# A change to a kernel

A Trainium2 kernel in raw Bass. Each change is traced through the code before it is run; then its result is given, and at the end why.

## The inputs

The reference program's inputs, by name, type and shape:

~~~text
L0_attn_x: float32 [4, 256, 256]
L0_attn_Wq: float32 [256, 256]
L0_attn_Wkv_down: float32 [64, 256]
L0_attn_Wk_up: float32 [256, 64]
L0_attn_Wv_up: float32 [256, 64]
L0_attn_Wo: float32 [256, 256]
L0_ffn_w_fc: float32 [1024, 256]
L0_ffn_w_proj: float32 [256, 1024]
~~~

## The kernel

This version passes the check below. Parts that the changes do not touch are left out, as marked.

~~~python
import concourse.bass as bass
from concourse import mybir
from contextlib import ExitStack
B, T, C, L, H, F = 4, 256, 256, 64, 16, 1024
HD = C // H
P = 128
WINDOW, SINK = 64, 4
TT_ = T // P
CC = C // P
FC = F // P
# ... lines 11 to 17 stand in the diff
NORM = 2.0 ** 8
KV_SCALE = 2.0 ** -6
LEAST = 2.0 ** -32
def layer_kernel(nc, x, wq, wkv, wku, wvu, wo, wfc, wproj, c_idf, c_idh, c_idb, c_mask0, c_mask1,
                 c_msink, c_bias, c_mov, c_rowlo, c_gmask, c_vsmask, c_vsones, out):
    fp32 = mybir.dt.float32
    bf16, fp16 = mybir.dt.bfloat16, mybir.dt.float16
# ... lines 25 to 28 left out
    with ctx:
        def sb(name, shape, dt):
            return ctx.enter_context(nc.sbuf_tensor(name, shape, dt))
        def sem(name):
            return ctx.enter_context(nc.semaphore(name))
        def flat(t):
            return t.rearrange("p a n -> p (a n)")
        idf = sb("idf", [P, P], fp32)
        idh = sb("idh", [P, P], fp16)
        idb = sb("idb", [P, P], bf16)
        mask0 = sb("mask0", [P, P], bf16)
        mask1 = sb("mask1", [P, T - BLK], bf16)
        msink = sb("msink", [P, H * SINK], bf16)
        bias = sb("bias", [BIAS_ROWS, 2 * H + 1, P], bf16)
# ... lines 43 to 49 stand in the diff
        wkv_r = sb("wkv_r", [L, C], fp32)
        wku_r = sb("wku_r", [P, CC, 2, L], fp32)
        wvu_r = sb("wvu_r", [P, CC, 2, L], fp32)
# ... lines 53 to 57 left out
        wkT = sb("wkT", [P, 2, H, 2, HD], fp16)
        wvT = sb("wvT", [P, 2, C], fp16)
# ... lines 60 to 82 left out
        un = sb("un", [P, 2], fp32)
# ... lines 84 to 96 left out
        lat = sb("lat", [P, T], fp16)
        latS = sb("latS", [P, H, SINK], fp16)
        qh = sb("qh", [P, NT * T], fp16)
        Q = sb("Q", [P, NT, T], fp16)
        KH = sb("KH", [P, NT, T], fp16)
# ... lines 102 to 124 stand in the diff
        att = sb("att", [P, TT_, C], fp32)
        ffn = sb("ffn", [P, TT_, C], fp32)
# ... lines 127 to 136 left out
        ring = [ctx.enter_context(nc.psum_tensor(f"ring{i}", [P, 2, 512], fp32)) for i in range(3)]
        aux = ctx.enter_context(nc.psum_tensor("aux", [P, 512], fp32))
        acc = ctx.enter_context(nc.psum_tensor("acc", [P, 512], fp32))
        ps_wq, ps_wkv = ring[0][:, 0, :], ring[0][:, 1, 0:CC * L]
        ps_wo, ps_wku, ps_wvu = ring[1][:, 0, :], ring[1][:, 1, 0:C], ring[1][:, 1, C:2 * C]
        def stage(name, per):
            return sem(name), per
        ld_id = sem("ld_id"); ld_const = sem("ld_const"); ld_wf = sem("ld_wf"); ld_wp = sem("ld_wp")
# ... lines 145 to 151 stand in the diff
        w_abs = sem("w_abs"); w_tot = sem("w_tot"); means = sem("means"); w_thr = sem("w_thr"); w_neg = sem("w_neg"); w_tern = sem("w_tern")
        dve_pro = sem("dve_pro")
        tr_x = stage("tr_x", 1); mm_lat = stage("mm_lat", 1); mm_q = stage("mm_q", 1)
        mm_k = stage("mm_k", 1); mm_v = stage("mm_v", 1)
# ... lines 156 to 169 stand in the diff
        att_ok = stage("att_ok", 1); xa_ok = stage("xa_ok", 1); o_ok = stage("o_ok", 1)
        def wait(eng, st, b, k=None):
            s, per = st
            v = b * per + (per if k is None else k)
            if v > 0:
                eng.wait_ge(s, v)
        x_v = x.rearrange("b (i p) c -> b p i c", p=P)
        out_v = out.rearrange("b (i p) c -> b p i c", p=P)
        def back_first(b):
# ... lines 179 to 185 stand in the diff
            return ([("f_q", f, 0, [(q_ok, f, 1)]), ("f_k", f, 0, [(kl_ok, f, 1)]), ("f_v", f, 0, [(v_ok, f, 1), (vs_ok, f, 1)])]
                    + [("f_p1", f, r, [(red1, f, r + 1)] + ([(red1s, f, 1)] if r == 5 else [])) for r in range(6)])
        ORDER = front_rows(0) + front_rest(0)
        for b in range(B):
# ... lines 190 to 194 left out
        def slot(name, b, i=0):
            return ring[(AT[(name, b, i)] + 2) % 3]
        block = ctx.enter_context(nc.Block())
        @block.sync
        def _(sp):
            sp.dma_start(idf[:], c_idf).then_inc(ld_id, 16)
            sp.dma_start(xin[:], x_v[0]).then_inc(ld_x[0], 16)
            for d in range(2):
                sp.dma_start(wku_r[:, :, d, :], wku.rearrange("(c p) k -> p c k", p=P)).then_inc(ld_w[2], 16)
# ... lines 204 to 210 stand in the diff
                sp.dma_start(view, src).then_inc(ld_const, 16)
            for b in range(B):
                wait(sp, xa_ok, b - 1)
                sp.dma_start(xres[:], x_v[b]).then_inc(ld_res[0], 16)
                wait(sp, o_ok, b)
                sp.dma_start(out_v[b], ob[:]).then_inc(st_out[0], 16)
            wait(sp, st_out, B - 1)
# ... lines 218 to 225 stand in the diff
                nc.gpsimd.tensor_tensor(rsq[:], sq[:], neghalf[:], ALU.pow).then_inc(rsqs, 1)
                pool.wait_ge(rsqs, 1)
                nc.gpsimd.tensor_tensor(root[:], sq[:], rsq[:], ALU.mult).then_inc(roots, 1)
            def row_factors(n):
# ... lines 230 to 234 left out
                nc.gpsimd.tensor_tensor(vr[:], mv1[:, :, 1], rs1[:], ALU.mult).then_inc(row2[0], 1)
                wait(pool, row2, n, 1)
                nc.gpsimd.tensor_tensor(vn[:], vr[:], rs1[:], ALU.mult).then_inc(row2[0], 1)
# ... lines 238 to 242 left out
            def first_scale(f):
# ... lines 244 to 246 left out
                nc.gpsimd.tensor_scalar(a1[:], rs2[:, f % 2, :], gam[:, 0:1], None, ALU.mult).then_inc(a1_ok[0], 1)
            def second_scale(b):
                wait(pool, varh, b)
                nc.gpsimd.tensor_scalar(veh[:], mvh[:, :, 1], FFN_EPS, None, ALU.add).then_inc(row_h[0], 1)
                wait(pool, row_h, b, 1)
                nc.gpsimd.tensor_tensor(rsh[:], veh[:], neghalf[:, 0:TT_], ALU.pow).then_inc(row_h[0], 1)
# ... lines 253 to 276 stand in the diff
                nc.gpsimd.tensor_tensor(xff[:], ffn[:], xres[:], ALU.add).then_inc(xa_ok[0], 1)
            def result(b):
# ... lines 279 to 283 left out
            norms()
            row_factors(1)
# ... lines 286 to 304 stand in the diff
        @block.scalar
        def _(act):
# ... lines 307 to 310 left out
            for n, w in enumerate((wq_r, wkv_r, wku_r, wvu_r, wo_r)):
                act.wait_ge(ld_w[n], 32 if n in (2, 3) else 16)
                if n == 0:
                    act.wait_ge(memsets, N_SET)
# ... lines 315 to 320 left out
            def first_weights():
                act.wait_ge(scales, 1)
                act.wait_ge(w_tr, 2)
                nc.scalar.activation(wkvT[:, 0], ps_wkv.rearrange("p (c l) -> p c l", c=CC).unsqueeze(2).to_broadcast([P, CC, 2, L]), ACT.Copy, scale=sc[:, 1:2]).then_inc(w_ev, 1)
                for c in range(CC):
                    nc.scalar.activation(wqT[:, 0, c, :, :, :], ps_wq[:, c * C:(c + 1) * C].rearrange("p (h e) -> p h e", h=H).unsqueeze(2).to_broadcast([P, H, 2, HD]),
                                         ACT.Copy, scale=sc[:, 0:1]).then_inc(w_ev, 1)
                act.wait_ge(w_tr, 3)
                nc.scalar.activation(woT[:, 0], ps_wo.rearrange("p (c k) -> p c k", c=CC), ACT.Copy, scale=sc[:, 4:5]).then_inc(w_ev, 1)
            def up_weights():
                nc.scalar.activation(wkT[:, 0], ps_wku.rearrange("p (h e) -> p h e", h=H).unsqueeze(2).to_broadcast([P, H, 2, HD]),
                                     ACT.Copy, scale=sc[:, 2:3]).then_inc(w_ev, 1)
                nc.scalar.activation(wvT[:, 0], ps_wvu, ACT.Copy, scale=sc[:, 3:4]).then_inc(w_ev, 1)
# ... lines 334 to 339 left out
            def weights_transposed():
                for c, src in enumerate((acc[:], aux[:])):
                    act.wait_ge(w_tr, 4 + c)
                    nc.scalar.activation(fcT[:, c, :], src.bitcast(fp16), ACT.Copy).then_inc(w_ev, 1)
                for j, src in enumerate((acc[:], aux[:])):
                    act.wait_ge(w_tr, 6 + j)
                    nc.scalar.activation(prT[:, 4 * j:4 * j + 4, :], src.bitcast(fp16).rearrange("p (k c) -> p k c", k=4),
                                         ACT.Copy).then_inc(w_ev, 1)
            def hidden(b, i):
# ... lines 349 to 353 left out
                nc.scalar.activation(gl[:, i, :], flat(slot("fc", b, i)), ACT.Gelu, scale=a1[:, i:i + 1]).then_inc(gelu[0], 1)
            def rows_high(f):
# ... lines 356 to 358 left out
                nc.scalar.activation(xhT[:], slot("f_tr", f)[:, 0, :].rearrange("p (c t) -> p c t", c=CC), ACT.Copy).then_inc(xh_ok[0], 1)
            def hidden_high(b, i):
# ... lines 361 to 363 left out
                nc.scalar.activation(gh[:, i].rearrange("p k n -> p (k n)"), flat(slot("t2T", b, i)),
                                     ACT.Copy, scale=gam_r[:, 0:1]).then_inc(gh_ok[0], 1)
# ... lines 366 to 383 stand in the diff
                nc.scalar.activation(lat[:], aux[:, 0:T], ACT.Copy).then_inc(lath_ok[0], 1)
                nc.scalar.activation(latS[:], aux[:, 0:SINK].unsqueeze(1).to_broadcast([P, H, SINK]),
                                     ACT.Copy).then_inc(lath_ok[0], 1)
            def queries_high(f):
                wait(act, mm_q, f)
                wait(act, q_ok, f - 1)
                nc.scalar.activation(qh[:], flat(slot("f_q", f)), ACT.Copy).then_inc(qh_ok[0], 1)
            def keys_high(f):
# ... lines 392 to 406 stand in the diff
                if i == 0:
                    wait(act, xa_ok, b - 1)
                nc.scalar.activation(ffn[:, i, :], acc[:, i * C:(i + 1) * C], ACT.Copy, scale=a2[:, i:i + 1]).then_inc(ffn_ok[0], 1)
            def attended(b):
                wait(act, mm_wo, b)
                wait(act, o_ok, b - 1)
                nc.scalar.activation(att[:], aux[:].rearrange("p (i c) -> p i c", i=TT_), ACT.Copy, scale=un[:, 1:2]).then_inc(att_ok[0], 1)
# ... lines 414 to 416 left out
            up_weights()
            latents_high(0)
# ... lines 419 to 425 stand in the diff
                if b + 2 < B:
                    next_rows(b + 2)
# ... lines 428 to 434 left out
                exponentials(b, 0)
                if more:
# ... lines 437 to 451 stand in the diff
            pro = [0]
            def did_pro(ins):
# ... lines 454 to 457 left out
            def squared_norms():
                dve.wait_ge(w_sqtot, 1)
                nc.vector.tensor_scalar(sq[:], acc[:, 0:10].rearrange("p (a c) -> p a c", a=5)[:, :, 0], LEAST, None, ALU.max).then_inc(bounds, 1)
            def scale_factors():
                dve.wait_ge(roots, 1)
                nc.vector.tensor_scalar(sc[:], rsq[:], NORM, None, ALU.mult).then_inc(scales, 1)
# ... lines 464 to 466 left out
                nc.vector.tensor_scalar(un[:], rr[:], root[:, 1:2], 1.0 / (NORM * KV_SCALE), ALU.mult, ALU.mult).then_inc(undo, 1)
            def weight_low_halves(up):
                def low(ev, k, lo, src, hi):
                    dve.wait_ge(w_ev, ev)
                    nc.vector.scalar_tensor_tensor(out=lo, in0=src, scalar=sc[0:src.shape[0], k:k + 1], in1=hi,
                                                   op0=ALU.mult, op1=ALU.subtract).then_inc(w_lo, 1)
                if not up:
                    dve.wait_ge(scales, 1)
                    for d in range(2):
                        low(1, 1, wkvT[:, 1, :, d, :], ps_wkv.rearrange("p (c l) -> p c l", c=CC), wkvT[:, 0, :, d, :])
                    for c in range(CC):
# ... lines 478 to 487 stand in the diff
                settle_pro()
                nc.vector.tensor_scalar(gam[:], gsum[:], 1.0 / (F * C), None, ALU.mult).then_inc(means, 1)
                did_pro(nc.vector.tensor_scalar(thr[:], gsum[:], 1.0 / (F * C), FFN_EPS, ALU.mult, ALU.add))
                did_pro(nc.vector.tensor_scalar(gam_c[:], gsum[:, 0:1], 1.0 / (F * C), LEAST ** 3, ALU.mult, ALU.max))
                settle_pro()
                nc.vector.tensor_scalar(nthr[:], thr[:], -0.5, None, ALU.mult).then_inc(w_thr, 1)
                nc.vector.tensor_scalar(pthr[:], thr[:], 0.5, None, ALU.mult).then_inc(w_thr, 1)
                dve.wait_ge(means, 1)
                nc.vector.reciprocal(gam_r[:], gam_c[:]).then_inc(means, 1)
                nc.vector.tensor_scalar(gam2[:], gam[:, 0:1], gam[:, 1:2], None, ALU.mult).then_inc(means, 1)
# ... lines 498 to 501 left out
            def first_ternary():
# ... lines 503 to 505 left out
                nc.vector.scalar_tensor_tensor(out=tern[:, 0], in0=flat(wfc_r), scalar=pthr[:, 0:1], in1=neg_t[:, 0],
                                               op0=ALU.is_gt, op1=ALU.subtract).then_inc(w_tern, 1)
            def second_ternary():
# ... lines 509 to 516 left out
                for c in range(CC):
                    nc.vector.tensor_scalar(tern[:, 1, c * F:(c + 1) * F], neg_t[:, 0, c * F:(c + 1) * F], tmean[:, c:c + 1], None,
                                            ALU.subtract).then_inc(w_tern, 1)
# ... lines 520 to 527 left out
            def row_norm(n):
# ... lines 529 to 531 left out
                for i in range(TT_):
                    nc.vector.tensor_scalar(xn[:, i, :], xin[:, i, :], mv1[:, i, 0:1], rs1[:, i:i + 1],
                                            ALU.subtract, ALU.mult).then_inc(xn_ok[0], 1)
            def rows_low(f):
                wait(dve, xh_ok, f)
                nc.vector.tensor_tensor(xlT[:], slot("f_tr", f)[:, 0, :].rearrange("p (c t) -> p c t", c=CC), xhT[:], ALU.subtract).then_inc(xl_ok[0], 1)
            def latents_low(f):
                wait(dve, lath_ok, f)
                nc.vector.tensor_tensor(lat[L:P], aux[L:P, 0:T], lat[L:P], ALU.subtract).then_inc(latl_ok[0], 1)
                nc.vector.tensor_tensor(latS[L:P], aux[L:P, 0:SINK].unsqueeze(1).to_broadcast([L, H, SINK]), latS[L:P], ALU.subtract).then_inc(latl_ok[0], 1)
            def queries(f):
                wait(dve, qh_ok, f)
                nc.vector.scalar_tensor_tensor(out=flat(Q), in0=qh[:], scalar=rowlo[:, 0:1], in1=flat(slot("f_q", f)),
                                               op0=ALU.mult, op1=ALU.add).then_inc(q_ok[0], 1)
            def keys_low(f):
                wait(dve, kh_ok, f)
                nc.vector.scalar_tensor_tensor(out=flat(KL), in0=flat(slot("f_k", f)), scalar=KV_SCALE,
                                               in1=flat(KH), op0=ALU.mult, op1=ALU.subtract).then_inc(kl_ok[0], 1)
                wait(dve, kl_ok, f)
                for d, s in ((BDH, KH), (BDL, KL)):
                    o = flat(d).rearrange("p (t n) -> p t n", t=NT)
# ... lines 553 to 566 stand in the diff
                if r < 2:
                    nc.vector.tensor_reduce(out=mx[:, 0, 8 * r:8 * r + 8], in_=src[:].rearrange("p a (t k) -> p (a t) k", t=NT),
                                            axis=AX.X, op=ALU.max).then_inc(red1[0], 1)
                else:
                    gp, tp = divmod(r - 2, 2)
# ... lines 572 to 574 left out
            def row_maxima(f):
# ... lines 576 to 579 left out
                nc.vector.tensor_tensor(flat(mm), flat(mx), flat(smx), ALU.max).then_inc(mm_ok[0], 1)
                wait(dve, mm_ok, f)
                wait(dve, mT, f - 1)
                nc.vector.tensor_scalar(mhl[:, :, 0, :], mm[:], -1.0, None, ALU.mult).then_inc(m_ok[0], 1)
                wait(dve, m_ok, f, 1)
                nc.vector.scalar_tensor_tensor(out=mhl[:, :, 1, :], in0=mm[:], scalar=-1.0, in1=mhl[:, :, 0, :],
                                               op0=ALU.mult, op1=ALU.subtract).then_inc(m_ok[0], 1)
            def maxima_moved(b):
                wait(dve, mT, b)
                wait(dve, s2, b - 1)
                nc.vector.tensor_copy(mov[BLK:BLK + 2 * H, :], aux[BLK:BLK + 2 * H, 0:T // 2].bitcast(bf16)).then_inc(mT_ok[0], 1)
            def hidden_stats(b, i):
# ... lines 592 to 597 left out
                nc.vector.bn_aggr(mvh[:, i, :], flat(sth[:, i])).then_inc(varh[0], 1)
            def hidden_low(b, i):
# ... lines 600 to 617 stand in the diff
                wait(dve, st_out, b - 1)
                nc.vector.scalar_tensor_tensor(out=ob[:], in0=aux[:].rearrange("p (i c) -> p i c", i=TT_), scalar=un[:, 1:2],
                                               in1=xff[:], op0=ALU.mult, op1=ALU.add).then_inc(o_ok[0], 1)
# ... lines 621 to 632 left out
            dve.wait_ge(ld_const, N_CONST)
            dve.wait_ge(memsets, N_SET)
# ... lines 635 to 641 stand in the diff
                maxima(0, r)
            row_maxima(0)
            for b in range(B):
                more = b + 1 < B
# ... lines 646 to 654 left out
                if more:
                    latents_low(b + 1)
                if b + 2 < B:
# ... lines 658 to 670 stand in the diff
                    row_maxima(b + 1)
                else:
                    last_result(b)
        @block.tensor
# ... lines 675 to 681 stand in the diff
                taken[0] += 1
                assert ORDER[n][:3] == (name, b, i), (ORDER[n][:3], name, b, i)
                if n >= 3:
                    for st, at, k in ORDER[n - 3][3]:
                        wait(pe, st, at, k)
                return ring[(n + 2) % 3]
            def weights_in():
# ... lines 689 to 708 left out
                nc.tensor.matmul(acc[:, 0:10], ones[:], flat(wsq), start=True, stop=True).then_inc(w_sqtot, 1)
            def weight_totals():
                pe.wait_ge(w_abs, FC + 1)
                pe.wait_ge(bounds, 1)
                nc.tensor.matmul(acc[:, 0:2 * FC], ones[:], flat(wsum), start=True, stop=True).then_inc(w_tot, 1)
            def first_ternary():
                pe.wait_ge(w_tern, 1)
                pe.wait_ge(means, 1)
                wait(pe, latl_ok, 0)
# ... lines 718 to 738 left out
            def latents(f):
# ... lines 740 to 743 left out
                wait(pe, exs, f - 1)
# ... lines 745 to 749 left out
            def q_products(f):
# ... lines 751 to 753 left out
                for t in range(NT):
                    for n, (x_half, w_half) in enumerate(HALVES):
                        for c in range(CC):
                            last = nc.tensor.matmul(s[:, t // 2, (t % 2) * T:(t % 2 + 1) * T],
                                                    wqT[:, w_half, c, G * t:G * t + G].rearrange("p h d e -> p (h d e)"), (xhT, xlT)[x_half][:, c, :],
                                                    start=(n == 0 and c == 0), stop=(n == 2 and c == CC - 1), skip_group_check=True)
                last.then_inc(mm_q[0], 1)
            def k_products(f):
                wait(pe, lath_ok, f)
# ... lines 763 to 784 stand in the diff
                nc.tensor.matmul(o[:, 0:H * SINK], idb[:], msink[:], start=True, stop=False, skip_group_check=True)
                for i in range(TT_):
                    for t in range(NT):
                        last = nc.tensor.matmul(o[:, i * H * SINK:(i + 1) * H * SINK], Q[:, t, i * P:(i + 1) * P], BDH[:, t, 0:H * SINK],
                                                start=False, stop=(t == NT - 1), skip_group_check=True)
                return last
            def window_maxima(f, r):
                if r == 0:
                    if f == 0:
                        pe.wait_ge(ld_const, N_CONST)
                    wait(pe, q_ok, f)
                    wait(pe, kh_ok, f)
                s = take("f_p1", f, r)
                q0, k0, heads, mask = (0, 0, range(NT), mask0) if r < 2 else (P, BLK, range(2 * (r % 2), 2 * (r % 2) + 2), mask1)
                n, gp = mask.shape[1], (r if r < 2 else (r - 2) // 2)
                for a in range(2):
                    nc.tensor.matmul(s[:, a, 0:n * len(heads)].rearrange("p (t k) -> p t k", t=len(heads)), idb[:],
                                     mask[:].unsqueeze(1).to_broadcast([P, len(heads), n]), start=True, stop=False, skip_group_check=True)
                for j, t in enumerate(heads):
                    for a in range(2):
                        g = 32 * (2 * gp + a)
                        last = nc.tensor.matmul(s[:, a, n * j:n * j + n], Q[g:g + 32, t, q0:q0 + P], KH[g:g + 32, t, k0:k0 + n],
                                                start=False, stop=True, skip_group_check=True)
                if r == 5:
                    last = sink_maxima(f, s[:, 0, 512 - TT_ * H * SINK:512])
                last.then_inc(s1[0], 1)
# ... lines 811 to 819 left out
            def maxima_transposed(b):
# ... lines 821 to 824 left out
                for i in range(TT_):
                    last = nc.tensor.transpose(aux[BLK:BLK + 2 * H, 0:T // 2].bitcast(bf16)[:, i * P:(i + 1) * P],
                                               mhl[:, i].rearrange("p a h -> p (a h)"), idb[:])
                last.then_inc(mT[0], 1)
# ... lines 829 to 842 stand in the diff
                        hm = NT * (2 * gp + a) + 2 * tp + j
                        nc.tensor.matmul(s[:, a, T * j:T * j + BLK], bias[:, hm, :], mov[:, 0:BLK],
                                         start=(j == 0), stop=False, skip_group_check=True)
                        nc.tensor.matmul(s[:, a, T * j + BLK:T * j + T], bias[:, H + hm, :], mov[:, BLK:T],
# ... lines 847 to 855 left out
                last.then_inc(s2[0], 1)
# ... lines 857 to 862 left out
            def second_product(b, i):
                wait(pe, glo_ok, b, i + 1)
                if i == 0:
                    wait(pe, y_ok, b - 1)
                    if b == 0:
                        pe.wait_ge(w_ev, N_EV + 4)
                for k in range(FC):
                    for src in (gh, glo):
# ... lines 871 to 909 stand in the diff
                for j in range(TT_):
                    for n, (y_half, w_half) in enumerate(HALVES):
                        for c in range(CC):
                            last = nc.tensor.matmul(aux[:, j * C:(j + 1) * C], (yhT, ylT)[y_half][:, c, j * P:(j + 1) * P], woT[:, w_half, c, :],
                                                    start=(n == 0 and c == 0), stop=(n == 2 and c == CC - 1), skip_group_check=True)
                last.then_inc(mm_wo[0], 1)
# ... lines 916 to 928 left out
            for b in range(B):
                more = b + 1 < B
# ... lines 931 to 944 left out
                second_product(b, 1)
# ... lines 946 to 962 stand in the diff
                        window_maxima(b + 1, r)
def shape_constants():
    import numpy as np
# ... lines 966 to 978 left out
    bias = np.zeros((BIAS_ROWS, 2 * H + 1, P), np.float32)
# ... lines 980 to 989 left out
    mov = np.zeros((BIAS_ROWS, T), np.float32)
    mov[0:BLK] = np.tile(np.eye(BLK), (1, T // BLK))
    mov[BLK + 2 * H:] = (sink != 0).T
    k["c_mov"] = bf16_bits(mov)
    p = np.arange(P)
    k["c_rowlo"] = -((p % 32) >= HD).astype(np.float32)[:, None]
# ... lines 996 to 1004 stand in the diff
def kernel(**inputs):
    import numpy as np
# ... lines 1007 to 1018 left out
~~~

## The check

Each version is built for the chip and then run in the instruction-level simulator with its race detector on. The run must end, and the outputs must be finite and agree with the reference within bounds. A version can fail by a data race, a semaphore race, a deadlock, NaN or inf, wrong values, a read of memory that it has not written, or a refusal by the build. The simulator fills memory that was never written with NaN and refuses most reads of bytes that still belong to an earlier tile.

## Change 1, to the kernel above

~~~diff
--- before.py
+++ after.py
@@ -11,7 +11,6 @@
 G = 4
 NT = H // G
 BLK = 64
-VW = HD + 1
 LN_EPS, FFN_EPS = 1e-5, 1e-6
 BIAS_ROWS = BLK + 2 * H + SINK
 MASKED = -(2.0 ** 100)
@@ -43,7 +42,7 @@
         mov = sb("mov", [BIAS_ROWS, T], bf16)
         rowlo = sb("rowlo", [P, 1], fp32)
         gmask = sb("gmask", [P, G], fp32)
-        vsmask = sb("vsmask", [H * SINK, H], fp32)
+        vsmask = sb("vsmask", [2 * H * SINK, H // 2], fp32)
         ones = sb("ones", [P, P], fp32)
         neghalf = sb("neghalf", [P, 5], fp32)
         wq_r = sb("wq_r", [P, CC, C], fp32)
@@ -102,23 +101,18 @@
         KL = sb("KL", [P, NT, T], fp16)
         BDH = sb("BDH", [P, NT, P], fp16)
         BDL = sb("BDL", [P, NT, P], fp16)
-        VH = sb("VH", [P, 3, H, VW], fp16)
-        VL = sb("VL", [P, 3, H, VW], fp16)
-        vs32 = sb("vs32", [H * SINK, H, HD], fp32)
-        VSH = sb("VSH", [H * SINK, H, VW], fp16)
-        VSL = sb("VSL", [H * SINK, H, VW], fp16)
+        V = sb("V", [P, 3, H // 2, 3, HD], fp32)
+        pair_ones = sb("pair_ones", [P, 3, HD], fp32)
+        vs = sb("vs", [2 * H * SINK, H // 2, HD], fp32)
+        vsones = sb("vsones", [2 * H * SINK, H // 2, HD], fp32)
         mx = sb("mx", [P, TT_, H], fp32)
         smx = sb("smx", [P, TT_, H], fp32)
         mm = sb("mm", [P, TT_, H], fp32)
         mhl = sb("mhl", [P, TT_, 2, H], bf16)
-        E32 = sb("E32", [P, 4, 2, 2 * T], fp32)
-        EH = sb("EH", [P, G, NT, T], fp16)
-        EL = sb("EL", [P, G, NT, T], fp16)
-        ES32 = sb("ES32", [H * SINK, T], fp32)
-        ESH = sb("ESH", [H * SINK, T], fp16)
-        ESL = sb("ESL", [H * SINK, T], fp16)
-        rden = sb("rden", [P, TT_, H], fp32)
-        y = sb("y", [P, TT_, C], fp32)
+        E = sb("E", [P, G, NT, T], fp32)
+        ES = sb("ES", [2 * H * SINK, T], fp32)
+        rden = sb("rden", [P, CC, T], fp32)
+        y = sb("y", [P, CC, T], fp32)
         yhT = sb("yhT", [P, CC, T], fp16)
         ylT = sb("ylT", [P, CC, T], fp16)
         xres = sb("xres", [P, TT_, C], fp32)
@@ -145,7 +139,7 @@
         ld_w = [sem(f"ld_w{n}") for n in ("q", "kv", "ku", "vu", "o")]
         ld_x = stage("ld_x", 16); ld_res = stage("ld_res", 16); st_out = stage("st_out", 16)
         memsets = sem("memsets")
-        N_SET = 8
+        N_SET = 10
         N_CONST = 16 * 11
         w_tr = sem("w_tr"); w_ev = sem("w_ev"); w_lo = sem("w_lo"); w_sq = sem("w_sq"); w_sqtot = sem("w_sqtot")
         bounds = sem("bounds"); rsqs = sem("rsqs"); roots = sem("roots"); scales = sem("scales"); undo = sem("undo")
@@ -156,14 +150,14 @@
         xh_ok = stage("xh_ok", 1); xl_ok = stage("xl_ok", 1)
         lath_ok = stage("lath_ok", 2); latl_ok = stage("latl_ok", 2); qh_ok = stage("qh_ok", 1); q_ok = stage("q_ok", 1)
         kh_ok = stage("kh_ok", 1); kl_ok = stage("kl_ok", 1); bd_ok = stage("bd_ok", 2)
-        vh_ok = stage("vh_ok", 1); v_ok = stage("v_ok", 1); vs_ok = stage("vs_ok", 3)
+        v_ok = stage("v_ok", 1); vs_ok = stage("vs_ok", 1)
         st1_ok = stage("st1_ok", TT_); var1 = stage("var1", TT_); ve1_ok = stage("ve1_ok", 1); rstd1 = stage("rstd1", 1); xn_ok = stage("xn_ok", TT_)
         row2 = stage("row2", 4); a1_ok = stage("a1_ok", 1)
         s1 = stage("s1", 6); red1 = stage("red1", 6); red1s = stage("red1s", 1)
         mm_ok = stage("mm_ok", 1); m_ok = stage("m_ok", 2); mT = stage("mT", 1); mT_ok = stage("mT_ok", 1)
-        s2 = stage("s2", 4); s2s = stage("s2s", 1); ex = stage("ex", 4); exh = stage("exh", 4); el_ok = stage("el_ok", 4); exs = stage("exs", 2); els = stage("els", 1)
-        pv = stage("pv", TT_); rden_ok = stage("rden_ok", TT_); y_ok = stage("y_ok", TT_); tr_y = stage("tr_y", 1)
-        yh_ok = stage("yh_ok", 1); yl_ok = stage("yl_ok", 1); mm_wo = stage("mm_wo", 1)
+        s2 = stage("s2", 4); s2s = stage("s2s", 1); ex = stage("ex", 4); exs = stage("exs", 1)
+        pv = stage("pv", CC); rden_ok = stage("rden_ok", CC); y_ok = stage("y_ok", CC)
+        yh_ok = stage("yh_ok", CC); yl_ok = stage("yl_ok", CC); mm_wo = stage("mm_wo", 1)
         fc = stage("fc", TT_); gelu = stage("gelu", TT_); tr_h = stage("tr_h", TT_); gh_ok = stage("gh_ok", TT_); glo_ok = stage("glo_ok", TT_)
         sth_ok = stage("sth_ok", 2 * TT_); varh = stage("varh", TT_); row_h = stage("row_h", 2); a2_ok = stage("a2_ok", 1)
         pr = stage("pr", TT_); ffn_ok = stage("ffn_ok", TT_)
@@ -179,7 +173,7 @@
             return ([("fc", b, i, [(gelu, b, i + 1)]) for i in range(TT_)])
         def back_mid(b):
             return ([("t2T", b, i, [(glo_ok, b, i + 1)]) for i in range(TT_)]
-                    + [("p2", b, r, [(exh, b, r + 1)]) for r in range(4)])
+                    + [("p2", b, r, [(ex, b, r + 1)]) for r in range(4)])
         def front_rows(f):
             return [("f_tr", f, 0, [(xl_ok, f, 1)])]
         def front_rest(f):
@@ -204,7 +198,7 @@
             sp.dma_start(wo_r[:], wo.rearrange("(c p) k -> p c k", p=P)).then_inc(ld_w[4], 16)
             sp.dma_start(wfc_r[:], wfc.rearrange("(c p) k -> p c k", p=P)).then_inc(ld_wf, 16)
             sp.dma_start(wpr_r[:], wproj.rearrange("(c p) k -> p c k", p=P)).then_inc(ld_wp, 16)
-            for dst, src in ((rowlo, c_rowlo), (gmask, c_gmask), (vsmask, c_vsmask), (idh, c_idh), (VSH, c_vsones),
+            for dst, src in ((rowlo, c_rowlo), (gmask, c_gmask), (vsmask, c_vsmask), (idh, c_idh), (vsones, c_vsones),
                              (idb, c_idb), (mask0, c_mask0), (mask1, c_mask1), (msink, c_msink), (mov, c_mov),
                              (bias, c_bias)):
                 view = dst[:].bitcast(mybir.dt.uint16) if dst.dtype == bf16 else dst[:]
@@ -218,8 +212,10 @@
         @block.gpsimd
         def _(pool):
             for n, (dst, v) in enumerate(((neghalf, -0.5), (wsq, 0.0), (ones, 1.0), (BDH, 0.0), (BDL, 0.0),
-                                          (VH, 1.0), (VL, 0.0), (VSL, 0.0))):
+                                          (V, 0.0))):
                 nc.gpsimd.memset(dst[:], v).then_inc(memsets, 1)
+            for part, v in ((wkT[:, 1], 0.0), (wvT[:, 1], 0.0), (pair_ones[:, 0:3:2], 1.0), (pair_ones[:, 1], 0.0)):
+                nc.gpsimd.memset(part, v).then_inc(memsets, 1)
             pool.wait_ge(memsets, N_SET)
             def norms():
                 pool.wait_ge(bounds, 1)
@@ -253,24 +249,6 @@
                 wait(pool, row_h, b, 2)
                 wait(pool, ffn_ok, b - 1)
                 nc.gpsimd.tensor_scalar(a2[:], rsh[:], gam2[:, 0:1], None, ALU.mult).then_inc(a2_ok[0], 1)
-            def low_half(b, r):
-                gp, tp = divmod(r, 2)
-                wait(pool, ex, b, r + 1)
-                wait(pool, exh, b, r + 1)
-                if r == 0:
-                    wait(pool, pv, b - 1)
-                at = (slice(None), slice(2 * gp, 2 * gp + 2), slice(2 * tp, 2 * tp + 2))
-                nc.gpsimd.tensor_tensor(EL[at].rearrange("p g t q -> p g (t q)"), E32[:, r],
-                                        EH[at].rearrange("p g t q -> p g (t q)"), ALU.subtract).then_inc(el_ok[0], 1)
-            def sink_low(b):
-                wait(pool, exs, b)
-                nc.gpsimd.tensor_tensor(ESL[:], ES32[:], ESH[:], ALU.subtract).then_inc(els[0], 1)
-            def sink_values(f):
-                wait(pool, pv, f - 1)
-                wait(pool, vs_ok, f, 1)
-                nc.gpsimd.tensor_copy(VSH[:, :, 0:HD], vs32[:]).then_inc(vs_ok[0], 1)
-                wait(pool, vs_ok, f, 2)
-                nc.gpsimd.tensor_tensor(VSL[:, :, 0:HD], vs32[:], VSH[:, :, 0:HD], ALU.subtract).then_inc(vs_ok[0], 1)
             def residual(b):
                 wait(pool, ffn_ok, b)
                 wait(pool, ld_res, b)
@@ -286,19 +264,12 @@
             first_scale(0)
             pool.wait_ge(w_thr, 2)
             nc.gpsimd.tensor_scalar(neg_t[:, 1], flat(wpr_r), nthr[:, 1:2], None, ALU.is_lt).then_inc(w_neg, 1)
-            pool.wait_ge(ld_const, N_CONST)
-            sink_values(0)
             for b in range(B):
                 second_scale(b)
-                low_half(b, 0)
                 if b + 2 < B:
                     row_factors(b + 2)
-                for r in range(1, 4):
-                    low_half(b, r)
-                sink_low(b)
                 if b + 1 < B:
                     first_scale(b + 1)
-                    sink_values(b + 1)
                 residual(b)
                 if b + 1 < B:
                     result(b)
@@ -366,18 +337,14 @@
             def sink_exponentials(b):
                 wait(act, s2s, b)
                 wait(act, pv, b - 1)
-                wait(act, els, b - 1)
-                for e in (ES32, ESH):
-                    nc.scalar.activation(e[:], aux[0:H * SINK, 0:T], ACT.Exp, scale=un[0:H * SINK, 0:1]).then_inc(exs[0], 1)
+                nc.scalar.activation(ES[:], aux[:, 0:T], ACT.Exp, scale=un[:, 0:1]).then_inc(exs[0], 1)
             def exponentials(b, r):
-                gp, tp = divmod(r, 2)
-                at = (slice(None), slice(2 * gp, 2 * gp + 2), slice(2 * tp, 2 * tp + 2))
-                src = slot("p2", b, r)
+                tp, gp = divmod(r, 2)
                 wait(act, s2, b, r + 1)
                 if r == 0:
-                    wait(act, el_ok, b - 1)
-                nc.scalar.activation(E32[:, r], src[:], ACT.Exp, scale=un[:, 0:1]).then_inc(ex[0], 1)
-                nc.scalar.activation(EH[at].rearrange("p g t q -> p g (t q)"), src[:], ACT.Exp, scale=un[:, 0:1]).then_inc(exh[0], 1)
+                    wait(act, pv, b - 1)
+                nc.scalar.activation(E[:, 2 * gp:2 * gp + 2, 2 * tp:2 * tp + 2, :].rearrange("p g t q -> p g (t q)"), slot("p2", b, r)[:],
+                                     ACT.Exp, scale=un[:, 0:1]).then_inc(ex[0], 1)
             def latents_high(f):
                 wait(act, mm_lat, f)
                 wait(act, mm_v, f - 1)
@@ -392,15 +359,16 @@
                 wait(act, mm_k, f)
                 wait(act, s2, f - 1)
                 nc.scalar.activation(flat(KH), flat(slot("f_k", f)), ACT.Copy, scale=KV_SCALE).then_inc(kh_ok[0], 1)
-            def values_high(f):
+            def values_moved(f):
                 wait(act, mm_v, f)
                 wait(act, pv, f - 1)
-                nc.scalar.activation(VH[:, :, :, 0:HD], flat(slot("f_v", f))[:, 0:3 * C]
-                                     .rearrange("p (j h d) -> p j h d", j=3, h=H), ACT.Copy, scale=KV_SCALE).then_inc(vh_ok[0], 1)
-            def transposed_high(b):
-                wait(act, tr_y, b)
-                wait(act, mm_wo, b - 1)
-                nc.scalar.activation(yhT[:], aux[:].rearrange("p (c t) -> p c t", c=CC), ACT.Copy).then_inc(yh_ok[0], 1)
+                nc.scalar.activation(V[:].rearrange("p j m s d -> p (j m) s d")[:, :, 0:3:2, :], flat(slot("f_v", f))[:, 0:3 * C]
+                                     .rearrange("p (m s d) -> p m s d", s=2, d=HD), ACT.Copy, scale=KV_SCALE).then_inc(v_ok[0], 1)
+            def attended_high(b, c):
+                wait(act, y_ok, b, c + 1)
+                if c == 0:
+                    wait(act, mm_wo, b - 1)
+                nc.scalar.activation(yhT[:, c, :], y[:, c, :], ACT.Copy).then_inc(yh_ok[0], 1)
             def ffn_scaled(b, i):
                 wait(act, pr, b)
                 wait(act, a2_ok, b)
@@ -419,7 +387,7 @@
             weight_magnitudes()
             queries_high(0)
             keys_high(0)
-            values_high(0)
+            values_moved(0)
             weights_transposed()
             for b in range(B):
                 more = b + 1 < B
@@ -437,15 +405,17 @@
                     latents_high(b + 1)
                 exponentials(b, 1)
                 exponentials(b, 2)
-                exponentials(b, 3)
                 ffn_scaled(b, 0)
                 ffn_scaled(b, 1)
+                exponentials(b, 3)
                 if more:
                     queries_high(b + 1)
+                attended_high(b, 0)
+                if more:
                     keys_high(b + 1)
-                    values_high(b + 1)
-                transposed_high(b)
-                if more:
+                attended_high(b, 1)
+                if more:
+                    values_moved(b + 1)
                     attended(b)
         @block.vector
         def _(dve):
@@ -478,10 +448,11 @@
                         for d in range(2):
                             low(3, 0, wqT[:, 1, c, :, d, :], ps_wq[:, c * C:(c + 1) * C].rearrange("p (h e) -> p h e", h=H), wqT[:, 0, c, :, d, :])
                 else:
+                    dve.wait_ge(memsets, N_SET)
                     low(4, 4, woT[:, 1], ps_wo.rearrange("p (c k) -> p c k", c=CC), woT[:, 0])
                     for d in range(2):
-                        low(6, 2, wkT[:, 1, :, d, :], ps_wku.rearrange("p (h e) -> p h e", h=H), wkT[:, 0, :, d, :])
-                    low(6, 3, wvT[:, 1], ps_wvu, wvT[:, 0])
+                        low(6, 2, wkT[0:L, 1, :, d, :], ps_wku[0:L].rearrange("p (h e) -> p h e", h=H), wkT[0:L, 0, :, d, :])
+                    low(6, 3, wvT[0:L, 1], ps_wvu[0:L], wvT[0:L, 0])
             def weight_means():
                 dve.wait_ge(w_tot, 1)
                 did_pro(nc.vector.tensor_reduce(out=gsum[:], in_=acc[:, 0:2 * FC].rearrange("p (a c) -> p a c", a=2), axis=AX.X, op=ALU.add))
@@ -553,14 +524,11 @@
                     o = bass.AP(o.tensor, o.offset, [o.ap[0], [P + SINK, NT], [NT * SINK, G], [1, SINK]])
                     nc.vector.tensor_tensor(o, s[:, :, 0:SINK].unsqueeze(2).to_broadcast([P, NT, G, SINK]),
                                             gmask[:].unsqueeze(1).unsqueeze(3).to_broadcast([P, NT, G, SINK]), ALU.mult).then_inc(bd_ok[0], 1)
-            def values_low(f):
-                wait(dve, vh_ok, f)
-                nc.vector.scalar_tensor_tensor(out=VL[:, :, :, 0:HD], in0=flat(slot("f_v", f))[:, 0:3 * C]
-                                               .rearrange("p (j h d) -> p j h d", j=3, h=H), scalar=KV_SCALE, in1=VH[:, :, :, 0:HD],
-                                               op0=ALU.mult, op1=ALU.subtract).then_inc(v_ok[0], 1)
-                wait(dve, vs_ok, f - 1)
-                nc.vector.scalar_tensor_tensor(out=vs32[:], in0=slot("f_v", f)[0:H * SINK, 1, C:2 * C].rearrange("p (h d) -> p h d", h=H), scalar=KV_SCALE,
-                                               in1=vsmask[:].unsqueeze(2).to_broadcast([H * SINK, H, HD]), op0=ALU.mult, op1=ALU.mult).then_inc(vs_ok[0], 1)
+            def sink_values(f):
+                wait(dve, v_ok, f)
+                wait(dve, pv, f - 1)
+                nc.vector.scalar_tensor_tensor(out=vs[:], in0=slot("f_v", f)[:, 1, C:C + P].rearrange("p (h d) -> p h d", d=HD), scalar=KV_SCALE,
+                                               in1=vsmask[:].unsqueeze(2).to_broadcast([P, H // 2, HD]), op0=ALU.mult, op1=ALU.mult).then_inc(vs_ok[0], 1)
             def maxima(f, r):
                 wait(dve, s1, f, r + 1)
                 src = slot("f_p1", f, r)
@@ -600,18 +568,20 @@
                 wait(dve, gh_ok, b, i + 1)
                 nc.vector.scalar_tensor_tensor(out=glo[:, i].rearrange("p k n -> p (k n)"), in0=flat(slot("t2T", b, i)), scalar=gam_r[:, 0:1],
                                                in1=gh[:, i].rearrange("p k n -> p (k n)"), op0=ALU.mult, op1=ALU.subtract).then_inc(glo_ok[0], 1)
-            def normalised(b, i):
-                wait(dve, pv, b, i + 1)
-                o = (acc if i == 0 else aux)[:, 0:H * VW].rearrange("p (h d) -> p h d", h=H)
-                nc.vector.reciprocal(rden[:, i, :], o[:, :, HD]).then_inc(rden_ok[0], 1)
-                wait(dve, rden_ok, b, i + 1)
-                if i == 0:
-                    wait(dve, tr_y, b - 1)
-                nc.vector.tensor_tensor(y[:, i, :].rearrange("p (h d) -> p h d", h=H), o[:, :, 0:HD],
-                                        rden[:, i, :].unsqueeze(2).to_broadcast([P, H, HD]), ALU.mult).then_inc(y_ok[0], 1)
-            def transposed_low(b):
-                wait(dve, yh_ok, b)
-                nc.vector.tensor_tensor(ylT[:], aux[:].rearrange("p (c t) -> p c t", c=CC), yhT[:], ALU.subtract).then_inc(yl_ok[0], 1)
+            def normalised(b, c):
+                wait(dve, pv, b, c + 1)
+                o = (acc, aux)[c]
+                nc.vector.reciprocal(rden[:, c, :], o[:, T:2 * T]).then_inc(rden_ok[0], 1)
+                wait(dve, rden_ok, b, c + 1)
+                if c == 0:
+                    wait(dve, yl_ok, b - 1)
+                    wait(dve, yh_ok, b - 1)
+                nc.vector.tensor_tensor(y[:, c, :], o[:, 0:T], rden[:, c, :], ALU.mult).then_inc(y_ok[0], 1)
+            def attended_low(b, c):
+                wait(dve, yh_ok, b, c + 1)
+                if c == 0:
+                    wait(dve, mm_wo, b - 1)
+                nc.vector.tensor_tensor(ylT[:, c, :], y[:, c, :], yhT[:, c, :], ALU.subtract).then_inc(yl_ok[0], 1)
             def last_result(b):
                 wait(dve, mm_wo, b)
                 wait(dve, xa_ok, b)
@@ -635,7 +605,7 @@
             queries(0)
             keys_low(0)
             first_ternary()
-            values_low(0)
+            sink_values(0)
             for r in range(6):
                 if r == 3:
                     second_ternary()
@@ -658,13 +628,15 @@
                     row_norm(b + 2)
                 if more:
                     queries(b + 1)
+                normalised(b, 0)
+                if more:
                     keys_low(b + 1)
-                    values_low(b + 1)
-                normalised(b, 0)
+                attended_low(b, 0)
                 normalised(b, 1)
                 if more:
+                    sink_values(b + 1)
                     maxima(b + 1, 0)
-                transposed_low(b)
+                attended_low(b, 1)
                 if more:
                     for r in range(1, 6):
                         maxima(b + 1, r)
@@ -675,7 +647,6 @@
         def _(pe):
             N_EV, N_LO = 6, 10
             HALVES = ((0, 0), (0, 1), (1, 0))
-            STACKED = ((0, P), (1, L))
             taken = [0]
             def take(name, b, i=0):
                 n = taken[0]
@@ -763,22 +734,24 @@
                 wait(pe, latl_ok, f)
                 if f == 0:
                     pe.wait_ge(w_lo, N_LO)
+                    pe.wait_ge(memsets, N_SET)
                 s = take("f_k", f)
                 for t in range(NT):
-                    for w_half, deep in STACKED:
+                    for w_half in range(2):
                         last = nc.tensor.matmul(s[:, t // 2, (t % 2) * T:(t % 2 + 1) * T],
-                                                wkT[0:deep, w_half, G * t:G * t + G].rearrange("p h d e -> p (h d e)"), lat[0:deep],
+                                                wkT[:, w_half, G * t:G * t + G].rearrange("p h d e -> p (h d e)"), lat[:],
                                                 start=(w_half == 0), stop=(w_half == 1), skip_group_check=True)
                 last.then_inc(mm_k[0], 1)
             def v_products(f):
                 s = take("f_v", f)
                 for j in range(3):
-                    for w_half, deep in STACKED:
-                        last = nc.tensor.matmul(s[:, j // 2, (j % 2) * C:(j % 2 + 1) * C], lat[0:deep, BLK * j:BLK * j + P],
-                                                wvT[0:deep, w_half], start=(w_half == 0), stop=(w_half == 1), skip_group_check=True)
-                for w_half, deep in STACKED:
-                    last = nc.tensor.matmul(s[0:H * SINK, 1, C:2 * C], latS[0:deep].rearrange("p h s -> p (h s)"), wvT[0:deep, w_half],
-                                            start=(w_half == 0), stop=(w_half == 1), skip_group_check=True)
+                    for w_half in range(2):
+                        last = nc.tensor.matmul(s[:, j // 2, (j % 2) * C:(j % 2 + 1) * C], lat[:, BLK * j:BLK * j + P],
+                                                wvT[:, w_half], start=(w_half == 0), stop=(w_half == 1), skip_group_check=True)
+                for w_half in range(2):
+                    for d in range(2):
+                        last = nc.tensor.matmul(s[BLK * d:BLK * d + BLK, 1, C:C + P], latS[:].rearrange("p h s -> p (h s)"), wvT[:, w_half, d * P:(d + 1) * P],
+                                                start=(w_half == 0), stop=(w_half == 1), skip_group_check=True)
                 last.then_inc(mm_v[0], 1)
             def sink_maxima(f, o):
                 wait(pe, bd_ok, f)
@@ -829,14 +802,17 @@
             def sink_scores(b):
                 wait(pe, mT_ok, b)
                 wait(pe, bd_ok, b)
-                nc.tensor.matmul(aux[:, 0:T], bias[:, 2 * H, :], mov[:], start=True, stop=False, skip_group_check=True)
+                n = H * SINK
+                for d in range(2):
+                    nc.tensor.matmul(aux[d * n:(d + 1) * n, 0:T], bias[:, 2 * H, 0:n], mov[:], start=True, stop=False, skip_group_check=True)
                 for t in range(NT):
                     for K in (BDH, BDL):
-                        last = nc.tensor.matmul(aux[:, 0:T], K[:, t, :], Q[:, t, :], start=False,
-                                                stop=(t == NT - 1 and K is BDL), skip_group_check=True)
+                        for d in range(2):
+                            last = nc.tensor.matmul(aux[d * n:(d + 1) * n, 0:T], K[:, t, 0:n], Q[:, t, :], start=False,
+                                                    stop=(t == NT - 1 and K is BDL), skip_group_check=True)
                 last.then_inc(s2s[0], 1)
             def window_scores(b, r):
-                gp, tp = divmod(r, 2)
+                tp, gp = divmod(r, 2)
                 s = take("p2", b, r)
                 for j in range(2):
                     for a in range(2):
@@ -871,39 +847,29 @@
                         last = nc.tensor.matmul(acc[:, i * C:(i + 1) * C], src[:, i, k, :], prT[:, k, :],
                                                 start=(i == 0 and k == 0 and src is gh), stop=(k == FC - 1 and src is glo), skip_group_check=True)
                 last.then_inc(pr[0], 1)
-            def values(b, probs, probs_sink, parts_v, first):
-                for i, o in ((0, acc), (1, aux)):
-                    for n, (_, vsink) in enumerate(parts_v):
-                        nc.tensor.matmul(o[:, 0:H * VW], probs_sink[:, i * P:(i + 1) * P], vsink[:].rearrange("p h d -> p (h d)"),
-                                         start=(first and n == 0), stop=False, skip_group_check=True)
-                    for h in range(H):
-                        t, g = divmod(h, G)
-                        parts = ((0, P, 0, 0),) if i == 0 else ((0, BLK, P, 1), (BLK, BLK, P + BLK, 2))
-                        for p0, m, q0, v in parts:
-                            for w, _ in parts_v:
-                                last = nc.tensor.matmul(o[p0:p0 + m, h * VW:(h + 1) * VW], probs[:, g, t, q0:q0 + m], w[:, v, h, :],
-                                                        start=False, stop=not first, skip_group_check=True)
-                    if not first:
-                        last.then_inc(pv[0], 1)
-            def values_high(b):
-                wait(pe, vs_ok, b)
-                wait(pe, v_ok, b)
-                wait(pe, exs, b)
-                wait(pe, exh, b)
-                wait(pe, ffn_ok, b)
-                if b + 1 < B:
-                    wait(pe, latl_ok, b + 1)
-                values(b, EH, ESH, ((VH, VSH), (VL, VSL)), True)
-            def values_low(b):
-                wait(pe, els, b)
-                wait(pe, el_ok, b)
-                values(b, EL, ESL, ((VH, VSH),), False)
-            def attended_transposed(b):
-                wait(pe, y_ok, b)
-                for c in range(CC):
-                    for i in range(TT_):
-                        last = nc.tensor.transpose(aux[:, c * T + i * P:c * T + (i + 1) * P], y[:, i, c * P:(c + 1) * P], idf[:])
-                last.then_inc(tr_y[0], 1)
+            def values(b, c):
+                n = H * SINK
+                wait(pe, ex, b, 2 * c + 2)
+                if c == 0:
+                    wait(pe, vs_ok, b)
+                    wait(pe, v_ok, b)
+                    wait(pe, exs, b)
+                    wait(pe, ffn_ok, b)
+                    if b + 1 < B:
+                        wait(pe, latl_ok, b + 1)
+                    for part, w in enumerate((vs, vsones)):
+                        for d, o in enumerate((acc, aux)):
+                            nc.tensor.matmul(o[:, part * T:(part + 1) * T], w[d * n:(d + 1) * n].rearrange("p h d -> p (h d)"), ES[d * n:(d + 1) * n],
+                                             start=(part == 0), stop=False, skip_group_check=True)
+                for s in range(2):
+                    for q0, m, j in ((0, P, 0), (P, BLK, 1), (P + BLK, BLK, 2)):
+                        for part in range(2):
+                            for k in range(4):
+                                t, g = divmod(8 * c + 2 * k + s, G)
+                                w = pair_ones[:, s:s + 2, :] if part else V[:, j, 4 * c + k, s:s + 2, :]
+                                last = nc.tensor.matmul((acc, aux)[c][32 * k:32 * k + 32, part * T + q0:part * T + q0 + m], w.rearrange("p a d -> p (a d)"),
+                                                        E[:, g, t, q0:q0 + m], start=False, stop=True, skip_group_check=True)
+                last.then_inc(pv[0], 1)
             def output_product(b):
                 wait(pe, yh_ok, b)
                 wait(pe, yl_ok, b)
@@ -946,17 +912,14 @@
                 window_scores(b, 3)
                 if more:
                     q_products(b + 1)
+                values(b, 0)
+                if more:
                     k_products(b + 1)
-                values_high(b)
+                values(b, 1)
                 if more:
                     v_products(b + 1)
-                values_low(b)
-                if more:
-                    window_maxima(b + 1, 0)
-                    window_maxima(b + 1, 1)
-                attended_transposed(b)
-                if more:
-                    window_maxima(b + 1, 2)
+                    for r in range(3):
+                        window_maxima(b + 1, r)
                 output_product(b)
                 if more:
                     for r in range(3, 6):
@@ -996,9 +959,8 @@
     k["c_gmask"] = (p[:, None] // 32 == np.arange(G)[None, :]).astype(np.float32)
     hm = np.arange(H * SINK) // SINK
     own = ((hm % NT) * G + hm // NT)[:, None] == np.arange(H)[None, :]
-    k["c_vsmask"] = own.astype(np.float32)
-    k["c_vsones"] = np.zeros((H * SINK, H, VW), np.float16)
-    k["c_vsones"][:, :, HD] = own
+    k["c_vsmask"] = np.concatenate([own[:, 0:H // 2], own[:, H // 2:]]).astype(np.float32)
+    k["c_vsones"] = np.repeat(k["c_vsmask"][:, :, None], HD, 2)
     return k
 _INS = ["L0_attn_x", "L0_attn_Wq", "L0_attn_Wkv_down", "L0_attn_Wk_up", "L0_attn_Wv_up", "L0_attn_Wo",
         "L0_ffn_w_fc", "L0_ffn_w_proj"]
~~~

### Trace

1. The hunks in order.
- `VW` is removed; `vsmask` becomes [128, 8].
- New fp32 buffers `V` [P,3,8,3,16], `pair_ones`, `vs`, `vsones`, `E`, `ES`; `rden` and `y` become [P,CC,T].
- `N_SET` goes from 8 to 10. Stage counts: `vs_ok` 1, `exs` 1, `yh_ok` and `yl_ok` 2. The "p2" slots are released on `ex`.
- `vsones` is loaded by DMA; the Pool memsets change; Pool's `low_half`, `sink_low` and `sink_values` go.
- ACT: one Exp per slot with `tp, gp` swapped, `values_moved`, `attended_high`; `ffn_scaled` moves before `exponentials(b, 3)`.
- DVE: low weights on rows 0:L, `sink_values`, `normalised`, `attended_low`, new order.
- PE: full-depth k and v products, split sink matmuls, new `values(b, c)`, transposes removed, new order.
- Host constants are reshaped.

2. Memset count: six in the first loop and four in the second give 10, which equals `N_SET`. The four new parts are disjoint. The constant list still holds 11 DMAs, matching `16 * 11`.

3. Zero rows of `wkT[:, 1]` and `wvT[:, 1]`. Pool writes them. DVE overwrites rows 0:L after `dve.wait_ge(memsets, N_SET)`, and PE reads them after `pe.wait_ge(memsets, N_SET)` at f = 0. Rows 64..127 stay 0 and multiply the low half of `lat`, so the product equals the old depth-L one. The `w_lo` count is 2+4+1+2+1 = 10. `V` and `pair_ones` sit behind the same PE wait. ACT's write of `V` follows `mm_v`, hence that wait.

4. Does a slot release wait on work behind it in PE order? PE now issues f_q(b+1), values(b,0), f_k, values(b,1), f_v, f_p1 0..2. The order of `take` calls is unchanged.
- f_q waits `ex` 2 and f_k waits `ex` 3.
- f_v waits `ex` 4; f_p1 0 waits `q_ok`; f_p1 1 waits `kl_ok`; f_p1 2 waits `v_ok` and `vs_ok`.
- values(b,0) needs `ffn_ok(b)`. ACT issues `ffn_scaled` before `exponentials(b, 3)`. It needs `pr(b)` from `second_product(b, 1)`, which PE issues before `window_scores(b, 3)`, and `a2_ok` from Pool, where `second_scale(b)` is first in the trip.
- ACT order: queries_high, attended_high(0) (`y_ok` 1), keys_high (`mm_k`), attended_high(1), values_moved (`mm_v`, `pv(b)`).
- DVE order: queries, normalised(0) (`pv` 1), keys_low (`kh_ok`), attended_low(0), normalised(1) (`pv` 2), sink_values (`v_ok`), maxima 0 (`s1`), attended_low(1).
Each wait is met by an instruction earlier on its producer's queue. PE's window_maxima 2 needs `vs_ok(b+1)`, which DVE gives before maxima 0. `output_product` needs `yl_ok` 2, given after maxima 0, whose `s1` increment comes earlier on PE. No cycle appears in the printed lines; the loop heads are left out.

5. Which `E` blocks does values(b,c) read? Head 8c+2k+s gives t = 2c or 2c+1 and g = 0..3. With `tp, gp = divmod(r, 2)`, r = 0,1 write t 0:2 and r = 2,3 write t 2:4. The wait `ex ≥ 4b + 2c + 2` covers exactly these. `window_scores` has the same swap. Overwrite of `E` and `ES` for b+1 waits `pv(b)` = 2b+2, placed on the last matmul of c = 1. The Trainium skill page "TensorE: Matmul & The Clock Gate" states that matmuls start and end in program order, so that increment covers all reads.

6. Same bank, two engines? `values_moved` (ACT) and `sink_values` (DVE) both read slot f_v; `wait(dve, v_ok, f)` orders them. `normalised(b,0)` reads `acc` after `pv` 1, while PE then writes only `aux` for c = 1. The sink matmuls start `aux` at c = 0. Its earlier readers include `sink_exponentials`, closed by `wait(pe, exs, b)`, and the latents, closed by `latl_ok(b+1)`. `acc` is closed by `ffn_ok`. `output_product` rewrites `aux` after `yl_ok` = 2b+2, which follows `yh_ok`, `y_ok` 2 and `rden_ok` 2. The next `second_product` waits `y_ok(b)`.

7. Row tiles in the sink matmuls of `values`. d = 0 reads partitions 0:64 into `acc`; d = 1 reads partitions 64:128 into `aux`, a different bank. The 128-deep matmuls that follow write `acc` at c = 0 directly after a 64-deep write to `aux`, and two instructions after a 64-deep write to `acc`. The Trainium skill page "PSUM — Partial Sum Buffer" reports collisions for different row tiles of one tiling mode in one bank and quadrant. Here `acc` receives row tile 0 only in 64-mode and then full-row matmuls, which share rows 0:64 with it. That case falls outside the measured collision, though the Trainium skill does not say more on mode changes.

8. Written-bits. Part 0 has `start=True` over 128 partitions, clears the bank's bits and writes columns 0:256. Part 1 has `start=False` on columns 256:512, finds the bits clear and overwrites. The window matmuls then add on quadrant k, over columns 0:128, 128:192 and 192:256 per part. In `sink_scores` each d starts its own two quadrants. In `v_products` the sink group at columns 256:384 of bank 1 clears bits after j = 2 (columns 0:256) has finished; data stays. d = 0 and d = 1 start quadrants 0-1 and 2-3 separately.

9. Values. `V[:, j, m]` is [V_even, 0, V_odd], since `0:3:2` receives (s, d) and the middle stays 0. With s = 0 the stationary is [V_even, 0]; with s = 1 it is [0, V_odd]. Output rows 32k + 16s belong to head 8c+2k+s, which is channel 128c + partition as `woT` expects. `pair_ones` is [1, 0, 1], so the denominators land on matching rows. Sink rows d·64+hm hold channels d·128.., masked by `own[:, 8d:8d+8]`; `vsones` repeats the mask in fp32 as [128,8,16]. `ES` holds two copies of the 64 sink rows. Every denominator includes its sink term.

10. Legality. All new value matmuls have fp32 on both operands, with output start partitions 0/32/64/96 and widths up to 256. `sink_values` has one PSUM input. `attended_low` has two SBUF inputs, both starting at partition 0. SBUF shrinks: `E32`+`EH`+`EL` took 32 KiB and `E` takes 16 KiB.

11. Removed waits. Pool's `ld_const` wait served only `VSH`. PE reads `vsones` after `pe.wait_ge(ld_const, N_CONST)` in window_maxima(0,0), and DVE reads `vsmask` after its own `ld_const` wait. `y` is rewritten after `yl_ok(b-1)` and `yh_ok(b-1)`; `yhT` and `ylT` after `mm_wo(b-1)`. `rden` reuse is ordered through the `yl_ok`/`pv` chain: `pv(b)` follows `ffn_ok(b)` and `second_product`'s `y_ok(b-1)`. `vs` waits `pv(f-1)`. `attended(b)` still follows `mm_wo`, and `wait(pe, exs, f - 1)` now counts 1 per batch.

12. No printed line leads to a certain fault. The riskiest new access is PE's write of `aux` in values(b,0) while other engines use that bank, closed by `exs` and `latl_ok(b+1)`. Next is the 64-deep to 128-deep change in one bank. The forecast is a pass.

Verdict before the run: it passes the check (chance of passing: 77 in 100).

### Result

The version passed the check. It also gave the right result on a Trainium2 chip.

## Why change 1 passed

A near version failed with a data race:

~~~text
RaceCondition: Serialization hazard (Pool instruction with Q7 core 4 writing SBUF partitions 64-79 then Pool instruction with Q7 core 0 writing SBUF partitions 64-79): the earlier instruction is Pool instruction #10 and engine Pool is only synchronized with Pool instructions through #4 when the current instruction issues; two Q7 cores both reading, or both writing, the same 16 SBUF partitions at the same time can corrupt data and hang the Pool engine (seen on trn2 hardware). Make the Pool engine wait for the earlier instruction's completion before it issues the current one.
Earlier instruction:
[cut]
~~~

From that version to this one (the hunks that bear on the fault; 5 others are left out):

~~~diff
--- before.py
+++ after.py
@@ -215,5 +215,5 @@
                                           (V, 0.0))):
                 nc.gpsimd.memset(dst[:], v).then_inc(memsets, 1)
-            for part, v in ((wkT[L:P, 1], 0.0), (wvT[L:P, 1], 0.0), (pair_ones[:, 0:3:2], 1.0), (pair_ones[:, 1], 0.0)):
+            for part, v in ((wkT[:, 1], 0.0), (wvT[:, 1], 0.0), (pair_ones[:, 0:3:2], 1.0), (pair_ones[:, 1], 0.0)):
                 nc.gpsimd.memset(part, v).then_inc(memsets, 1)
             pool.wait_ge(memsets, N_SET)
@@ -449,4 +449,5 @@
                             low(3, 0, wqT[:, 1, c, :, d, :], ps_wq[:, c * C:(c + 1) * C].rearrange("p (h e) -> p h e", h=H), wqT[:, 0, c, :, d, :])
                 else:
+                    dve.wait_ge(memsets, N_SET)
                     low(4, 4, woT[:, 1], ps_wo.rearrange("p (c k) -> p c k", c=CC), woT[:, 0])
                     for d in range(2):
@@ -525,8 +526,8 @@
                                             gmask[:].unsqueeze(1).unsqueeze(3).to_broadcast([P, NT, G, SINK]), ALU.mult).then_inc(bd_ok[0], 1)
             def sink_values(f):
-                wait(dve, mm_v, f)
+                wait(dve, v_ok, f)
                 wait(dve, pv, f - 1)
-                nc.vector.scalar_tensor_tensor(out=vs[:], in0=slot("f_v", f)[0:H * SINK, 1, C:2 * C].rearrange("p (h d) -> p h d", h=H), scalar=KV_SCALE,
-                                               in1=vsmask[:].unsqueeze(2).to_broadcast([H * SINK, H, HD]), op0=ALU.mult, op1=ALU.mult).then_inc(vs_ok[0], 1)
+                nc.vector.scalar_tensor_tensor(out=vs[:], in0=slot("f_v", f)[:, 1, C:C + P].rearrange("p (h d) -> p h d", d=HD), scalar=KV_SCALE,
+                                               in1=vsmask[:].unsqueeze(2).to_broadcast([P, H // 2, HD]), op0=ALU.mult, op1=ALU.mult).then_inc(vs_ok[0], 1)
             def maxima(f, r):
                 wait(dve, s1, f, r + 1)
@@ -570,10 +571,11 @@
             def normalised(b, c):
                 wait(dve, pv, b, c + 1)
-                nc.vector.reciprocal(rden[:, c, :], aux[:, c * T:(c + 1) * T]).then_inc(rden_ok[0], 1)
+                o = (acc, aux)[c]
+                nc.vector.reciprocal(rden[:, c, :], o[:, T:2 * T]).then_inc(rden_ok[0], 1)
                 wait(dve, rden_ok, b, c + 1)
                 if c == 0:
                     wait(dve, yl_ok, b - 1)
                     wait(dve, yh_ok, b - 1)
-                nc.vector.tensor_tensor(y[:, c, :], acc[:, c * T:(c + 1) * T], rden[:, c, :], ALU.mult).then_inc(y_ok[0], 1)
+                nc.vector.tensor_tensor(y[:, c, :], o[:, 0:T], rden[:, c, :], ALU.mult).then_inc(y_ok[0], 1)
             def attended_low(b, c):
                 wait(dve, yh_ok, b, c + 1)
@@ -855,15 +858,15 @@
                     if b + 1 < B:
                         wait(pe, latl_ok, b + 1)
-                nc.tensor.matmul(acc[:, c * T:(c + 1) * T], vs[:, 8 * c:8 * c + 8, :].rearrange("p h d -> p (h d)"), ES[0:n],
-                                 start=(c == 0), stop=False, skip_group_check=True)
-                nc.tensor.matmul(aux[:, c * T:(c + 1) * T], vsones[n:2 * n, 8 * c:8 * c + 8, :].rearrange("p h d -> p (h d)"), ES[n:2 * n],
-                                 start=(c == 0), stop=False, skip_group_check=True)
+                    for part, w in enumerate((vs, vsones)):
+                        for d, o in enumerate((acc, aux)):
+                            nc.tensor.matmul(o[:, part * T:(part + 1) * T], w[d * n:(d + 1) * n].rearrange("p h d -> p (h d)"), ES[d * n:(d + 1) * n],
+                                             start=(part == 0), stop=False, skip_group_check=True)
                 for s in range(2):
                     for q0, m, j in ((0, P, 0), (P, BLK, 1), (P + BLK, BLK, 2)):
-                        for o in (acc, aux):
+                        for part in range(2):
                             for k in range(4):
                                 t, g = divmod(8 * c + 2 * k + s, G)
-                                w = V[:, j, 4 * c + k, s:s + 2, :] if o is acc else pair_ones[:, s:s + 2, :]
-                                last = nc.tensor.matmul(o[32 * k:32 * k + 32, c * T + q0:c * T + q0 + m], w.rearrange("p a d -> p (a d)"),
+                                w = pair_ones[:, s:s + 2, :] if part else V[:, j, 4 * c + k, s:s + 2, :]
+                                last = nc.tensor.matmul((acc, aux)[c][32 * k:32 * k + 32, part * T + q0:part * T + q0 + m], w.rearrange("p a d -> p (a d)"),
                                                         E[:, g, t, q0:q0 + m], start=False, stop=True, skip_group_check=True)
                 last.then_inc(pv[0], 1)
~~~

The tightest place was the new Pool zeroing of the low weight halves. This version writes `(wkT[:, 1], 0.0), (wvT[:, 1], 0.0)`, so all ten memsets start at partition 0. The near version wrote `wkT[L:P, 1]` and `wvT[L:P, 1]`, starting at partition 64.

The deciding rule comes from the message: two Q7 cores must not write the same 16 partitions at once, and the cores are counted from the operand's start partition. A memset from partition 64 puts core 0 on 64-79; a memset from partition 0 puts core 4 there. The first wait comes only after all ten memsets. The pair is likely `wkT[L:P, 1]` after a full-height memset of the first loop; the message is cut. The Trainium skill page "GPSIMD Engine Reference" warns that consecutive Pool instructions are no barrier between cores. The eight memsets of the kernel before the change all started at partition 0.

Full-height zeroing now covers rows 0:L, which DVE also writes. The added `dve.wait_ge(memsets, N_SET)` orders the zeros first; a version with full-height zeroing and without this wait is not run.

The near version also let `sink_values` wait on `mm_v` instead of `v_ok`, and had `normalised` read `acc` and `aux` while PE still wrote them for c = 1. Those bank conflicts were not reached (not run); `wait(dve, v_ok, f)` and `o = (acc, aux)[c]` close them here.

The trace in hindsight. The forecast was right. Steps 3 and 6 covered some other lines that differ from the near version: the DVE wait on `memsets`, the `v_ok` wait, one bank per c. No run shows that these decided the result. The trace never checked the start partitions of the Pool memsets; step 2 tested only count and disjoint bytes, which the near version also met.

Step 7 stands: the sink matmuls go acc, aux, acc, aux, so the first 128-deep write to `acc` is the second instruction after the last 64-deep one.

Steps 4, 6, 9 and 11 rested partly on left-out loop heads, waits and constants. The chip run gave right values, which eases step 7's mode-change doubt for that run.

To carry over. When a change adds back-to-back Pool compute instructions with no wait between them, compare the start partitions of their operands, not only their bytes. If a memset is widened to start at partition 0, check that later writers of the newly covered rows wait on it.
